# A change to a kernel

A Trainium2 kernel in raw Bass. Each change is traced through the code before it is run; then its result is given, and at the end why.

## The inputs

From the reference program:

~~~python
kernel_name = 'mk_prb_d1_jaxref_r8_b5fa3d'
~~~

The reference program's inputs, by name, type and shape:

~~~text
L0_attn_x: float32 [16, 256, 256]
L0_attn_gamma: float32 [256]
L0_attn_beta: float32 [256]
L0_attn_W1: float32 [128, 256]
L0_attn_b1: float32 [128]
L0_attn_W2: float32 [64, 128]
L0_attn_b2: float32 [64]
L0_attn_W3: float32 [1, 64]
L0_attn_b3: float32 [1]
L0_attn_Wqkv: float32 [192, 256]
L0_attn_bqkv: float32 [192]
L0_attn_Wout: float32 [256, 64]
L0_attn_bout: float32 [256]
L0_ffn_router: float32 [256, 8]
L0_ffn_w_up_gate: float32 [8, 256, 352]
L0_ffn_w_down: float32 [8, 176, 256]
L0_ffn_shared_w_up_gate: float32 [256, 1408]
L0_ffn_shared_w_down: float32 [704, 256]
~~~

## The kernel

This version passes the check below. Parts that the changes do not touch are left out, as marked.

~~~python
import concourse.bass as bass
from concourse import mybir
from contextlib import ExitStack
def lsn_attention_moe_block(
    nc: bass.Bass,
    x_d: bass.AP,
    gamma_d: bass.AP,
    beta_d: bass.AP,
    w1t_d: bass.AP,
    b1_d: bass.AP,
    w2t_d: bass.AP,
    b2_d: bass.AP,
# ... lines 13 to 24 left out
):
# ... lines 26 to 30 left out
    AX = mybir.AxisListType.X
    ds = bass.ds
    P = 128
    NB, S, D = x_d.shape
    DC = D // P
    NT = NB * S // P
    HALVES = S // P
    F1, G2 = w2t_d.shape
    KD = woutt_d.shape[0]
    HEADS, HD = 32, KD // 32
    TOPK = max(1, int(S * 0.1))
    ROUNDS = (TOPK + 7) // 8
    EPS = 1e-5
    SCALE = float(HD) ** -0.5
    E = router_d.shape[1]
    TOKENS = NB * S
    CAP = -(-TOKENS * 2 * 5 // (E * 4))
    SLOTS = E * CAP
    I = wdn_d.shape[1]
# ... lines 50 to 54 left out
    UNIT = 4
    STEP_ROWS = 2 * UNIT
    STEPS = P // STEP_ROWS
    BSTEPS = HALVES * STEPS
    R1 = 4
    R2 = 4
    NPE = CAP // P
# ... lines 62 to 67 left out
    kv_dram = nc.dram_tensor("kv_rows", (TOKENS, 2 * KD), f32, kind="Internal").ap()
    slot_dram = nc.dram_tensor("slot_inputs", (SLOTS, D), f32, kind="Internal").ap()
    yslot_dram = nc.dram_tensor("slot_outputs", (SLOTS, D), f32, kind="Internal").ap()
    ctx = ExitStack()
    with ctx:
# ... lines 73 to 78 left out
        qao = sb("qao", [P, NT, KD])
        w1t = sb("w1t", [P, DC, F1])
        wqkvt = sb("wqkvt", [P, DC, 3 * KD])
        router = sb("router", [P, DC, E])
# ... lines 83 to 89 left out
        bqkv = sb("bqkv", [P, 3 * KD])
# ... lines 91 to 93 left out
        ones = sb("ones", [P, P])
        iota8 = sb("iota8", [P, E])
        batch_row = sb("batch_row", [P, NB])
        route_w = sb("route_w", [P, NT, 2])
        slot_get = sb("slot_get", [P, NT, 2], u32)
        slot_put = sb("slot_put", [P, NT * 2], u32)
        ARENA = 31392
        arena = sb("arena", [P, ARENA])
        arena_at = nc.sbuf_base - 4 * ARENA
        taken = [0]
        def halves(name, n, *dims):
            pair = []
            for half in ("high", "low"):
                pair.append(nc.alloc_sbuf_tensor_at(f"{name}_{half}", [P, *dims], f32r, offset=arena_at + 4 * taken[0]))
                part(n)
            return pair
        def part(n, *dims):
            at = taken[0]
            taken[0] = at + n
            assert taken[0] <= ARENA
            view = arena[:, at:at + n]
            if len(dims) == 1:
                return view.rearrange("p (a b) -> p a b", a=dims[0])
            if len(dims) == 2:
                return view.rearrange("p (a b c) -> p a b c", a=dims[0], b=dims[1])
            return view
        hneg = part(TOKENS)
        hb = part(TOKENS)
        rows_base = taken[0]
        r1 = part(R1 * STEP_ROWS * S, R1, STEP_ROWS)
        r2 = part(R2 * 2 * 512, R2)
        attn_base = taken[0]
        kvg = part(2 * TOPK * 2 * KD, 2, TOPK)
        prod = part(TOPK * KD, TOPK)
        sc = part(TOPK * HEADS, TOPK)
        pv = part(TOPK * KD, TOPK)
        z0 = part(S)
        z1 = part(S)
        pair_end = taken[0]
        top8 = sb("top8", [P, ROUNDS, 8])
        idx8 = sb("idx8", [P, ROUNDS, 8], u32)
        gidx = sb("gidx", [P, 2, ROUNDS * 8], u32)
        smax = sb("smax", [P, HEADS])
        sden = sb("sden", [P, HEADS])
        srec = sb("srec", [P, HEADS])
        aosum = sb("aosum", [P, KD])
        taken[0] = rows_base
        xn1s = part(HALVES * D, HALVES)
# ... lines 142 to 153 stand in the diff
        logits = part(NT * E, NT)
        best = part(NT * E, NT)
        besti = part(NT * E, NT).bitcast(u32)
        expert = part(NT * 2, NT)
        dlog = part(NT)
        edlog = part(NT)
        eden = part(NT)
        hot = [part(NT * E, NT) for _ in range(2)]
        hots = part(NT * E, NT)
        filled = part(NT * E, NT)
        base = part(NT * E, NT)
        hotpos = [part(NT * E, NT) for _ in range(2)]
        pos = part(NT * 2, NT)
        posc = part(NT * 2, NT)
        slotf = part(NT * 2, NT)
        over = part(NT * 2, NT)
        valid = part(NT * 2, NT)
        assert taken[0] <= attn_base + 2 * TOPK * 2 * KD
        taken[0] = 0
        xe = [part(2 * D, 2) for _ in range(GPE)]
        wug = part(DC * 2 * I, DC)
        wdn = part(2 * D, 2)
        wug_r, wdn_r = [], []
        for i in range(2):
            wug_r.append(halves(f"wug{i}", DC * 2 * I, DC, 2 * I))
            wdn_r.append(halves(f"wdn{i}", 2 * D, 2, D))
            if i == 0:
                assert taken[0] <= 2 * TOKENS
        xTe_r = [halves(f"xTe{i}", DC * 256, DC, 256) for i in range(2)]
        sge = [part(2 * 256, 2) for _ in range(2)]
        hTe_r = [halves(f"hTe{i}", 2 * 256, 2, 256) for i in range(2)]
        oute = [part(2 * D, 2) for _ in range(2)]
        experts_end = taken[0]
        swug = part(DC * 2 * J, DC)
        swdn = part((JC + 1) * D, JC + 1)
        assert taken[0] <= attn_base
        taken[0] = attn_base
# ... lines 191 to 193 left out
        taken[0] = 0
# ... lines 195 to 199 left out
        aos = part(CT * KD, CT)
        assert taken[0] <= experts_end
# ... lines 202 to 204 left out
        ps = ctx.enter_context(nc.psum_tensor("ps", [P, 8, 512], f32))
        ps_t1 = ps[:, 0, :].rearrange("p (c s) -> p c s", c=DC)
        ps_t2 = ps[:, 1, :].rearrange("p (c s) -> p c s", c=DC)
        ps_h = ps[:, 2, 0:S]
        ps_qkv = ps[:, 3, :].rearrange("p (h n) -> p h n", h=HALVES)
        ps_logit = ps[:, 4, 0:HALVES * E].rearrange("p (h n) -> p h n", h=HALVES)
        ps_before = ps[:, 7, 0:NT * E].rearrange("p (t e) -> p t e", e=E)
        ps_count = ps[:, 7, NT * E:2 * NT * E].rearrange("p (t e) -> p t e", e=E)
# ... lines 213 to 219 left out
        def ps_sim(h):
            return ps[:, 6 + h, 0:S]
# ... lines 222 to 234 left out
        ln_step = [sem(f"ln{r + 1}_step") for r in range(2)]
# ... lines 236 to 244 left out
        qkv_ready = sem("qkv_ready")
        qkv_saved = sem("qkv_saved")
        kv_stored = sem("kv_stored")
        staged = sem("staged")
        xT1_kept = sem("xT1_kept")
        slots_zeroed = sem("slots_zeroed")
        route_step = sem("route_step")
        hot_ready = sem("hot_ready")
        dlog_ready = sem("dlog_ready")
        exp_routed = sem("exp_routed")
        counts_ready = sem("counts_ready")
        route_done = sem("route_done")
# ... lines 257 to 305 left out
        START = 1
        started = [*ln_step, logits_ready, logits_saved, t1_ready, t2_ready, xT1s_ready, xn2T_ready, h_saved, qkv_ready, qkv_saved, kv_stored,
# ... lines 308 to 310 left out
        LN = [4 * HALVES + 1, 3 * HALVES + 1]
# ... lines 312 to 314 left out
        GROUPS = STEPS // 2
        def dve_rows(s):
            return 6 if s % STEPS < 4 else 5
        passed = {name: sem(f"{name}_passed") for name in ("dve", "pe", "pool")}
        def wait_alone(eng, name, what, value):
            eng.wait_ge(what, value)
            eng.sem_inc(passed[name], 1)
# ... lines 322 to 332 left out
        def _(sp):
# ... lines 334 to 336 left out
            for s in started:
                sp.sem_inc(s, START)
# ... lines 339 to 362 left out
            def store_batch(b):
                sp.dma_start(zv[:, ds(b, 1), :].rearrange("p k n -> p (k n)"), zeros).then_inc(slots_zeroed, 16)
                sp.wait_ge(qkv_saved, START + b * 2 + 2)
                sp.dma_start(kv_dram[ds(b * S, S), :].rearrange("(h p) n -> p h n", p=P), kvs)\
                  .then_inc(kv_stored, 16)
# ... lines 368 to 373 left out
            sp.wait_ge(route_done, 1)
            sp.wait_ge(ln_step[0], START + NB * LN[0])
            def stage(b):
                sp.dma_start(xstage[:, :, :], xn1[:, ds(b * HALVES, HALVES), :]).then_inc(staged, 16)
                sp.dma_start(istage[:, :], slot_put[:, ds(b * (HALVES * 2), HALVES * 2)]).then_inc(staged, 16)
# ... lines 379 to 384 left out
            def expert_rows(dram, j, g):
                return dram[ds((j * 2 + g // GPE) * CAP, CAP), :].rearrange("(p n) d -> p n d", p=P)[:, 2 * (g % GPE):2 * (g % GPE) + 2, :]
# ... lines 387 to 414 left out
            sp.dma_start(swdn[0:KD, JC, :], woutt_d).then_inc(shared_loaded, 16)
            sp.dma_start(swdn[KD:KD + TAIL, JC, :], swdn_d[JC * P:J, :]).then_inc(shared_loaded, 16)
            expert_pair(0, True, False)
            with sp.Fori(1, E // 2 - 1) as j:
                expert_pair(j, False, False)
            expert_pair(E // 2 - 1, False, True)
            for g in (GB - 2, GB - 1):
                store_group(E // 2 - 1, g)
            sp.wait_ge(xt_done, GB * (E // 2))
# ... lines 424 to 434 left out
        def _(pool):
# ... lines 436 to 439 left out
            nc.gpsimd.memset(ones[:, :], 1.0).then_inc(made, 1)
            nc.gpsimd.memset(neg_half, -0.5).then_inc(made, 1)
            pool.wait_ge(made, 6)
            nc.gpsimd.affine_select(out=ident[:, :], in_=ident[:, :], compare_op=ALU.not_equal, fill=1.0, base=0,
                                    pattern=[[-1, P]], channel_multiplier=1).then_inc(made, 1)
            nc.gpsimd.affine_select(out=earlier[:, :], in_=earlier[:, :], compare_op=ALU.is_gt, fill=0.0, base=0,
                                    pattern=[[1, P]], channel_multiplier=-1).then_inc(made, 1)
            nc.gpsimd.iota(iota8[:, :], pattern=[[1, E]], base=0, channel_multiplier=0,
                           allow_small_or_imprecise_dtypes=True).then_inc(made, 1)
            nc.gpsimd.iota(batch_row[:, :], pattern=[[S, NB]], base=0, channel_multiplier=0,
                           allow_small_or_imprecise_dtypes=True).then_inc(made, 1)
            def inverse_root(b, r):
                pool.wait_ge(ln_step[r], START + b * LN[r] + (2 * HALVES + 1))
                nc.gpsimd.tensor_tensor(rstd[:, r, :], veps[:, r, :], neg_half, ALU.pow).then_inc(rstd_ready[r], 1)
# ... lines 454 to 458 left out
            pool.wait_ge(kv_stored, START + 16 * NB)
            pool.wait_ge(slots_zeroed, 16 * NB)
            def scatter_tile(b, h):
                if h == 0:
                    wait_alone(pool, "pool", staged, b * 32 + 32)
                for k in range(2):
                    pool.indirect_dma_start(
                        out=slot_dram, out_offset=bass.IndirectOffsetOnAxis(ap=istage[:, 2 * h + k:2 * h + k + 1], axis=0),
                        in_=xstage[:, h, :], in_offset=None, bounds_check=SLOTS - 1, oob_is_err=False).then_inc(scattered, 16)
            def gather_tile(t, h, first):
                wait_alone(pool, "pool", sim_copied, t + 1)
                nc.gpsimd.affine_select(out=z0, in_=z0, compare_op=ALU.not_equal, fill=0.0, base=P * h,
                                        pattern=[[-1, S]], channel_multiplier=1).then_inc(diag_cleared, 1)
# ... lines 472 to 482 left out
                nc.gpsimd.tensor_tensor(prod, kvg[:, h, :, 0:KD],
                                        qao[:, ds(t, 1), :].to_broadcast([P, TOPK, KD]), ALU.mult)\
# ... lines 485 to 494 left out
            def split(parts, high_done, low_done, before):
                for i, (w, high, low) in enumerate(parts):
                    nc.gpsimd.tensor_copy(high, w).then_inc(high_done, 1)
                    wait_alone(pool, "pool", high_done, before + (i + 1))
                    nc.gpsimd.tensor_tensor(low, w, high.bitcast(f32), ALU.subtract).then_inc(low_done, 1)
                    wait_alone(pool, "pool", low_done, before + (i + 1))
            with pool.Fori(2, E // 2) as j:
# ... lines 502 to 513 left out
            with pool.Fori(0, NCH) as c:
# ... lines 515 to 517 left out
                nc.gpsimd.tensor_tensor(xT_r[1][:, :, :], xT1[:, :, ds(c * (CT * P), CT * P)], xT_r[0][:, :, :].bitcast(f32),
                                        ALU.subtract).then_inc(xT_split, 1)
                pool.wait_ge(down_done, GB * (E // 2))
                pool.wait_ge(y_stored[0], 16 * GB // 2 * (E // 2))
                pool.wait_ge(y_stored[1], 16 * GB // 2 * (E // 2))
# ... lines 523 to 525 left out
                nc.gpsimd.tensor_copy(ysidx[:, :, :], slot_get[:, ds(c * CT, CT), :]).then_inc(ysidx_ready, 1)
# ... lines 527 to 533 left out
                nc.gpsimd.tensor_tensor(resid, resid, xn1[:, ds(c * CT, CT), :], ALU.add).then_inc(resid_ready, 1)
                pool.wait_ge(resid_ready, c * 2 + 1)
                nc.gpsimd.tensor_tensor(resid, resid, bout[:, :].unsqueeze(1).to_broadcast([P, CT, D]), ALU.add)\
                    .then_inc(resid_ready, 1)
        @block.tensor
        def _(pe):
            pe.wait_ge(consts_loaded, CONSTS)
            pe.wait_ge(made, 10)
            def transpose_first(b):
                pe.wait_ge(ln_step[0], START + b * LN[0] + (LN[0] - HALVES))
# ... lines 544 to 556 left out
            def transpose_second(b):
                pe.wait_ge(ln_step[1], START + b * LN[1] + LN[1])
# ... lines 559 to 563 left out
            def project(b):
# ... lines 565 to 570 left out
                for h in range(HALVES):
                    for c in range(DC):
                        last = nc.tensor.matmul(ps_qkv[:, h, 0:3 * KD], xn2T[:, c, h * P:(h + 1) * P], wqkvt[:, c, :],
                                                start=(c == 0), stop=(c == DC - 1))
                last.then_inc(qkv_ready, 1)
            transpose_first(0)
            router_logits(0)
            with pe.Fori(0, NB - 1) as b:
                transpose_first(b + 1)
                transpose_second(b)
                router_logits(b + 1)
                project(b)
            transpose_second(NB - 1)
            project(NB - 1)
            pe.wait_ge(h_saved, START + 2 * NB)
            pe.wait_ge(qkv_saved, START + 2 * NB)
            def count_choices():
                pe.wait_ge(hot_ready, 1)
                hv = hots.rearrange("p t e -> p (t e)")
                nc.tensor.matmul(ps[:, 7, 0:NT * E], earlier[:, :], hv, start=True, stop=True)
                nc.tensor.matmul(ps[:, 7, NT * E:2 * NT * E], ones[:, :], hv, start=True, stop=True).then_inc(counts_ready, 1)
            def layer2(b, s, first):
                pe.wait_ge(r1_dve, b * BSTEPS + (s + 1))
                pe.wait_ge(r1_act, b * BSTEPS + (s + 1))
                if not (first and s < PS2):
                    pe.wait_ge(r2_done, b * BSTEPS + (ps2_before(s) + 1))
                for u in range(2):
                    for v in range(2):
                        last = nc.tensor.matmul(ps_l2(s)[v * G2:(v + 1) * G2, u, :], w2t[:, :],
                                                r1[:, s % R1, 4 * u + 2 * v:4 * u + 2 * v + 2, :], start=True, stop=True)
                last.then_inc(l2_done, 1)
            def layer3(steps, s):
                pe.wait_ge(r2_done, steps)
                q, h = s % STEPS // 2, s // STEPS
                for a in range(2):
                    for c in range(4):
                        at = 32 - (UNIT * q + a)
                        last = nc.tensor.matmul(ps_sim(h)[32 * c:32 * c + 32, :], w3win[:, at:at + 32],
                                                r2[:, (s - 1 + c // 2) % R2, 512 * (c % 2) + a * S:512 * (c % 2) + (a + 1) * S],
                                                start=(q == 0 and a == 0), stop=(q == GROUPS - 1 and a == 1))
                last.then_inc(l3_done, 1)
# ... lines 612 to 618 stand in the diff
                    if s == 1 and not first:
                        layer3(b * BSTEPS, BSTEPS - 1)
                    elif s % 2 == 1 and s > 1:
                        if s % STEPS == 3 and not first:
                            pe.wait_ge(sim_copied, b * HALVES + (s // STEPS - 1))
                        layer3(b * BSTEPS + (s - 1), s - 2)
            pair_batch(0, True)
            with pe.Fori(1, NB) as b:
                pair_batch(b, False)
            layer3(NB * BSTEPS, BSTEPS - 1)
            def products(to, weights, moving, first, last_one):
                for i, (a, b) in enumerate(((0, 0), (0, 1), (1, 0))):
                    mm = nc.tensor.matmul(to, weights[a], moving[b], start=(first and i == 0), stop=(last_one and i == 2))
                return mm
            def transpose_slots(j, g, first):
                if first and g < 2:
                    pe.wait_ge(sim_copied, NT - 1 + g)
                else:
                    pe.wait_ge(xt_low, j * GB + (g - 1))
                pe.wait_ge(xe_loaded[g % GPE], j * 32 + (g // GPE + 1) * 16)
                for n in range(2):
                    for c in range(DC):
                        last = nc.tensor.transpose(ps_xt(g)[:, c, n * P:(n + 1) * P],
                                                   xe[g % GPE][:, n, c * P:(c + 1) * P], ident[:, :])
                last.then_inc(xt_done, 1)
            def gate_up(j, g, first):
                i = g // GPE
                if g % GPE == 0:
                    pe.wait_ge(we_low, j * 6 + (3 * i + 3))
                pe.wait_ge(xt_low, j * GB + (g + 1))
                if not (first and g < 2):
                    pe.wait_ge(mul_done, j * GB + (g - 1))
                for to, col, w in ((ps_gate(g), 0, IM), (ps_up(g), IM, IM), (ps_tail(g), 2 * IM, 2 * TAIL)):
                    for c in range(DC):
# ... lines 653 to 674 left out
            with pe.Fori(1, E // 2) as j:
                expert_pair(j, False)
            down(E // 2 - 1, GB - 1, False)
            pe.wait_ge(shared_split, 4)
            pe.wait_ge(down_copied, GB * (E // 2))
            with pe.Fori(0, NCH) as c:
                pe.wait_ge(xT_split, c * 2 + 2)
                for m in range(JC + 1):
                    if m == JC:
                        pe.wait_ge(ao_fetched, c + 1)
                        wait_alone(pe, "pe", aoT_low, START + c)
                        for n in range(CT):
                            last = nc.tensor.transpose(ps[0:KD, 4, n * P:(n + 1) * P], aos[:, n, :], ident[:, :])
# ... lines 688 to 690 left out
                    for bank, at in ((2 * (m % 2), m * P), (2 * (m % 2) + 1, (JC + m) * P)) if m < JC else ((5, 2 * JC * P),):
                        for k in range(DC):
                            last = products(ps[:, bank, :], [w[:, k, at:at + P] for w in swug_r], [x[:, k, :] for x in xT_r],
# ... lines 694 to 701 left out
                pe.wait_ge(comb_step, START + c * CS)
                pe.wait_ge(slow_done, c * (JC + 1) + (JC - 1))
                for n in (0, 2):
                    down(n, range(JC - 1))
                pe.wait_ge(slow_done, c * (JC + 1) + JC)
                for n in (0, 2):
                    down(n, (JC - 1,))
                pe.wait_ge(slow_done, (c + 1) * (JC + 1))
                pe.wait_ge(aoT_low, START + c + 1)
                for n in (0, 2):
                    down(n, (JC,))
                for n in (1, 3):
                    down(n, range(JC + 1))
        def step_rows(s):
            return [32 * (2 * (s % 2) + k // UNIT) + UNIT * (s % STEPS // 2) + k % UNIT for k in range(STEP_ROWS)]
        @block.scalar
        def _(act):
            act.wait_ge(consts_loaded, CONSTS)
            def keep_first(b):
                act.wait_ge(t1_ready, START + b + 1)
                act.wait_ge(logits_ready, START + b)
                nc.scalar.activation(xT1s, ps_t1, ACT.Copy).then_inc(xT1s_ready, 1)
                nc.scalar.activation(xT1[:, :, ds(b * S, S)], ps_t1, ACT.Copy).then_inc(xT1_kept, 1)
            def keep_second(b):
                act.wait_ge(t2_ready, START + b + 1)
                act.wait_ge(qkv_ready, START + b)
                for c in range(DC):
                    nc.scalar.activation(xn2T[:, c, :], ps_t2[:, c, :], ACT.Identity, scale=gamma[:, c:c + 1],
                                         bias=beta[:, c:c + 1]).then_inc(xn2T_ready, 1)
                act.wait_ge(h_ready, b + 1)
                nc.scalar.activation(hneg[:, ds(b * S, S)], ps_h, ACT.Copy, scale=-1.0).then_inc(h_saved, 1)
                nc.scalar.activation(hb[:, ds(b * S, S)], ps_h, ACT.Identity, bias=b1[:, 0:1]).then_inc(h_saved, 1)
            keep_first(0)
            with act.Fori(0, NB - 1) as b:
# ... lines 736 to 743 stand in the diff
                if not (first and s < R1):
                    act.wait_ge(l2_done, b * BSTEPS + (s - R1 + 1))
                rows = step_rows(s)
                for k in range(dve_rows(s), STEP_ROWS):
                    at = b * S + ((s // STEPS) * P + rows[k])
                    last = nc.scalar.activation(r1[:, s % R1, k, :], hneg[:, ds(b * S, S)], ACT.Relu, bias=hb[:, ds(at, 1)])
# ... lines 750 to 755 stand in the diff
            def copy_sim(t, h, first):
                act.wait_ge(l3_done, t * GROUPS + GROUPS)
                if not first:
                    act.wait_ge(topk_step, t * TS)
                nc.scalar.activation(z0, ps_sim(h), ACT.Identity, bias=b3[:, 0:1]).then_inc(sim_copied, 1)
            def exp_scores(t):
                act.wait_ge(attn_step, t * AS + 3)
                nc.scalar.activation(sc, sc, ACT.Exp, scale=SCALE).then_inc(exp_ready, 1)
            def pair_batch(b, first):
# ... lines 765 to 771 stand in the diff
                        copy_sim(b * HALVES + (h - 1), 1 - h, first)
                    if not (first and s == 0):
                        relu2(b * BSTEPS + s, (s - 1) % BSTEPS, None if first and s - 1 < R2 else b * (BSTEPS // 2) + ((s - 1) // 2 - 1))
                    if s % STEPS == 10 and not first:
                        exp_scores(b * HALVES + (h - 2))
            pair_batch(0, True)
            with act.Fori(1, NB) as b:
                pair_batch(b, False)
            relu2(NB * BSTEPS, BSTEPS - 1, NB * (BSTEPS // 2) - 2)
            act.wait_ge(r1_dve, NB * BSTEPS)
            def weights_high(e):
                act.wait_ge(we_loaded, (e + 1) * 48)
                if e >= 2:
                    act.wait_ge(down_done, (e - 1) * GPE)
                for w, high, low in expert_weights(e % 2):
                    nc.scalar.activation(high, w, ACT.Copy).then_inc(we_high, 1)
            def slots_high(j, g, first):
                act.wait_ge(xt_done, j * GB + (g + 1))
                if not (first and g < 2):
                    act.wait_ge(gu_done, j * GB + (g - 1))
                nc.scalar.activation(xTe_r[g % 2][0][:, :, :], ps_xt(g), ACT.Copy).then_inc(xt_high, 1)
            def copy_down(j, g, first):
                act.wait_ge(down_done, j * GB + (g + 1))
                if not (first and g < 2):
                    act.wait_ge(y_stored[g % 2], j * (GB // 2 * 16) + g // 2 * 16)
                nc.scalar.activation(oute[g % 2], ps_down(g), ACT.Copy).then_inc(down_copied, 1)
            def expert_pair(j, peeled):
                first = peeled and j == 0
                if not first:
                    slots_high(j, 0, first)
                for g in range(GB):
                    if g < GB - 1 and not (first and g == 0):
                        slots_high(j, g + 1, first)
# ... lines 805 to 820 left out
                        exp_scores(NT - 1)
            weights_high(0)
            copy_sim(NT - 1, 1, False)
            for g in range(2):
                slots_high(0, g, True)
            exp_scores(NT - 2)
            for j in range(2):
                expert_pair(j, True)
            with act.Fori(2, E // 2) as j:
                expert_pair(j, False)
            copy_down(E // 2 - 1, GB - 1, False)
            act.wait_ge(down_done, GB * (E // 2))
            with act.Fori(0, NCH) as c:
                def high(m):
                    rows = slice(0, P) if m < JC else slice(KD, KD + TAIL)
                    act.wait_ge(smul_done, c * (JC + 1) + (m + 1))
                    nc.scalar.activation(hTs_r[0][rows, m, :], sgs[m % 2][rows], ACT.Copy).then_inc(shigh_done, 1)
                act.wait_ge(sdown_done, START + c * CT)
                for m in range(JC + 1):
                    if m == JC:
                        act.wait_ge(aoT_done, START + c + 1)
                        nc.scalar.activation(hTs_r[0][0:KD, JC, :], ps[0:KD, 4, :], ACT.Copy).then_inc(aoT_high, 1)
                    act.wait_ge(sgu_done, START + c * (JC + 1) + (m + 1))
                    if m >= 2:
                        act.wait_ge(slow_done, c * (JC + 1) + (m - 1))
                    if m < JC:
                        nc.scalar.activation(sgs[m % 2], ps[:, 2 * (m % 2), :], ACT.Silu).then_inc(ssilu_done, 1)
                    else:
                        nc.scalar.activation(sgs[m % 2][KD:KD + TAIL], ps[0:TAIL, 5, :], ACT.Silu).then_inc(ssilu_done, 1)
                    if m:
                        high(m - 1)
                high(JC)
        @block.vector
# ... lines 854 to 871 stand in the diff
                for h in range(HALVES):
                    nc.vector.tensor_scalar((xn2s if r else xn1s)[:, h, :], tokens(b, h), mv[:, r, h, 0:1],
                                            rstd[:, r, h:h + 1], ALU.subtract, ALU.mult).then_inc(ln_step[r], 1)
            def normalize_in_place(b):
                for h in range(HALVES):
                    nc.vector.tensor_scalar(tokens(b, h), tokens(b, h), mv[:, 0, h, 0:1], rstd[:, 0, h:h + 1],
                                            ALU.subtract, ALU.mult).then_inc(ln_step[0], 1)
            def save_logits(b):
                dve.wait_ge(logits_ready, START + b + 1)
                nc.vector.tensor_copy(logits[:, ds(b * HALVES, HALVES), :], ps_logit).then_inc(logits_saved, 1)
            def save_projections(b):
                dve.wait_ge(qkv_ready, START + b + 1)
                nc.vector.tensor_tensor(qao[:, ds(b * HALVES, HALVES), :], ps_qkv[:, :, 0:KD],
                                        bqkv[:, 0:KD].unsqueeze(1).to_broadcast([P, HALVES, KD]), ALU.add).then_inc(qkv_saved, 1)
                dve.wait_ge(kv_stored, START + b * 16)
                nc.vector.tensor_tensor(kvs, ps_qkv[:, :, KD:3 * KD],
# ... lines 888 to 900 stand in the diff
                normalize_in_place(b + 1)
            both_layernorms(0)
            dve.wait_ge(consts_loaded, CONSTS)
# ... lines 904 to 910 stand in the diff
            save_projections(NB - 1)
            steps = [0]
            def link(ins):
# ... lines 914 to 963 stand in the diff
                if not (first and s < R1):
                    dve.wait_ge(l2_done, b * BSTEPS + (s - R1 + 1))
            def relu1_rows(b, s, ks):
                rows = step_rows(s)
                for k in ks:
                    at = b * S + ((s // STEPS) * P + rows[k])
                    row = nc.vector.tensor_scalar(r1[:, s % R1, k, :], hneg[:, ds(b * S, S)], hb[:, ds(at, 1)], 0.0, ALU.add, ALU.max)
                    if k == dve_rows(s) - 1:
                        row.then_inc(r1_dve, 1)
            zs = [z0, z1, z0, z1]
            def topk_max(t, r):
                if r == 0:
                    wait_alone(dve, "dve", diag_cleared, t + 1)
                else:
                    wait_alone(dve, "dve", topk_step, t * TS + 3 * r)
                nc.vector.max(top8[:, r, :], zs[r]).then_inc(topk_step, 1)
            def topk_find(t, r):
                wait_alone(dve, "dve", topk_step, t * TS + (3 * r + 1))
                if r < ROUNDS - 1:
                    nc.vector.match_replace(zs[r + 1], top8[:, r, :], zs[r], LOWEST).then_inc(topk_step, 1)
                nc.vector.max_index(idx8[:, r, :], top8[:, r, :], zs[r]).then_inc(topk_step, 1)
            def topk_rows(t, h, b, r):
                dve.wait_ge(topk_step, t * TS + min(3 * r + 3, TS))
                nc.vector.tensor_scalar(gidx[:, h, 8 * r:8 * r + 8], idx8[:, r, :], batch_row[:, ds(b, 1)], None, ALU.add)\
                    .then_inc(idx_ready, 1)
            def attention(t, h, a):
                n = t * AS
                if a == 0:
                    dve.wait_ge(prod_ready, t + 1)
                    nc.vector.tensor_tensor(sc.rearrange("p r h -> p (r h)"),
                                            prod.rearrange("p r (h d) -> p (r h) d", d=2)[:, :, 0],
                                            prod.rearrange("p r (h d) -> p (r h) d", d=2)[:, :, 1], ALU.add).then_inc(attn_step, 1)
                elif a == 1:
                    dve.wait_ge(attn_step, n + 1)
                    nc.vector.tensor_reduce(smax[:, :], sc.rearrange("p r h -> p h r"), AX, ALU.max).then_inc(attn_step, 1)
                elif a == 2:
                    dve.wait_ge(attn_step, n + 2)
                    nc.vector.tensor_tensor(sc, sc, smax[:, :].unsqueeze(1).to_broadcast([P, TOPK, HEADS]), ALU.subtract)\
                        .then_inc(attn_step, 1)
                elif a == 3:
                    dve.wait_ge(exp_ready, t + 1)
                    nc.vector.tensor_reduce(sden[:, :], sc.rearrange("p r h -> p h r"), AX, ALU.add).then_inc(attn_step, 1)
                elif a == 4:
                    dve.wait_ge(attn_step, n + 4)
                    nc.vector.reciprocal(srec[:, :], sden[:, :]).then_inc(attn_step, 1)
                elif a == 5:
                    nc.vector.tensor_tensor(pv.rearrange("p r (h d) -> p r h d", d=2),
                                            kvg[:, h, :, KD:2 * KD].rearrange("p r (h d) -> p r h d", d=2),
                                            sc.unsqueeze(3).to_broadcast([P, TOPK, HEADS, 2]), ALU.mult).then_inc(attn_step, 1)
                elif a == 6:
                    dve.wait_ge(attn_step, n + 6)
                    nc.vector.tensor_reduce(aosum[:, :], pv.rearrange("p r k -> p k r"), AX, ALU.add).then_inc(attn_step, 1)
                elif a == 7:
                    dve.wait_ge(attn_step, n + 7)
                    nc.vector.tensor_tensor(qao[:, ds(t, 1), :].rearrange("p o (h d) -> p (o h) d", d=2),
                                            aosum[:, :].rearrange("p (h d) -> p h d", d=2),
                                            srec[:, :].unsqueeze(2).to_broadcast([P, HEADS, 2]), ALU.mult).then_inc(attn_step, 1)
            AT = {7: (0,), 8: (1,), 9: (2,), 13: (3,), 14: (4, 5), 15: (6, 7)}
            TOP = 6
            def pair_batch(b, first):
                for s in range(BSTEPS):
                    h, s16 = s // STEPS, s % STEPS
                    r = s16 - TOP
# ... lines 1027 to 1036 stand in the diff
                        topk_max(prev, r)
                    if topk and r:
                        topk_rows(prev, 1 - h, prev_b, r - 1)
                    for a in () if first else AT.get(s16, ()):
                        attention(b * HALVES + (h - 2), h, a)
                    relu1_rows(b, s, range(2, n))
                    if topk and r < ROUNDS:
                        topk_find(prev, r)
            pair_batch(0, True)
            with dve.Fori(1, NB) as b:
                pair_batch(b, False)
            def weights_low(e):
                for i, (w, high, low) in enumerate(expert_weights(e % 2)):
                    dve.wait_ge(we_high, 3 * e + (i + 1))
                    nc.vector.tensor_tensor(low, w, high.bitcast(f32), ALU.subtract).then_inc(we_low, 1)
            def slots_low(j, g):
                dve.wait_ge(xt_high, j * GB + (g + 1))
                nc.vector.tensor_tensor(xTe_r[g % 2][1][:, :, :], ps_xt(g), xTe_r[g % 2][0][:, :, :].bitcast(f32), ALU.subtract)\
                    .then_inc(xt_low, 1)
            def gate_times_up(j, g):
                dve.wait_ge(silu_done, j * GB + (g + 1))
                for (rows, h, high, low), up in zip(expert_activations(g), (ps_up(g), ps_tail(g)[TAIL:2 * TAIL])):
                    last = nc.vector.tensor_tensor(h, h, up, ALU.mult)
                last.then_inc(mul_done, 1)
            def activations_low(j, g):
                dve.wait_ge(h_high, j * GB + (g + 1))
                for rows, h, high, low in expert_activations(g):
                    last = nc.vector.tensor_tensor(low, h, high.bitcast(f32), ALU.subtract)
                last.then_inc(h_low, 1)
            EAT = [{4: (3, 4), 5: (5,), 6: (6,), 7: (7,)}, {2: (0,), 3: (1,), 4: (2,), 6: (3,), 7: (4, 5), 8: (6,), 9: (7,)}]
            def expert_pair(j, peeled):
                first = peeled and j == 0
                if not first:
                    slots_low(j, 0)
# ... lines 1071 to 1090 left out
            with dve.Fori(2, E // 2) as j:
                expert_pair(j, False)
            with dve.Fori(0, NCH) as c:
                def low(m):
                    rows = slice(0, P) if m < JC else slice(KD, KD + TAIL)
                    dve.wait_ge(shigh_done, c * (JC + 1) + (m + 1))
                    nc.vector.tensor_tensor(hTs_r[1][rows, m, :], sgs[m % 2][rows], hTs_r[0][rows, m, :].bitcast(f32), ALU.subtract)\
                        .then_inc(slow_done, 1)
                dve.wait_ge(sdown_done, START + c * CT)
                for m in range(JC + 1):
                    if m == JC:
                        dve.wait_ge(aoT_high, c + 1)
                        nc.vector.tensor_tensor(hTs_r[1][0:KD, JC, :], ps[0:KD, 4, :], hTs_r[0][0:KD, JC, :].bitcast(f32), ALU.subtract)\
                            .then_inc(aoT_low, 1)
                    dve.wait_ge(ssilu_done, c * (JC + 1) + (m + 1))
                    rows, bank = (slice(0, P), 2 * (m % 2) + 1) if m < JC else (slice(KD, KD + TAIL), 5)
                    nc.vector.tensor_tensor(sgs[m % 2][rows], sgs[m % 2][rows], ps[rows, bank, :], ALU.mult)\
# ... lines 1108 to 1113 left out
                for n in range(CT):
                    dve.wait_ge(sdown_done, START + c * CT + (n // 2 + 3))
                    nc.vector.scalar_tensor_tensor(fin[:, n, :], ys[:, n, 0, :], route_w[:, ds(c * CT + n, 1), 0:1].rearrange("p a b -> p (a b)"),
                                                   ps[:, 6 + n // 2, (n % 2) * D:(n % 2 + 1) * D], ALU.mult, ALU.add)\
                        .then_inc(comb_step, 1)
                for n in range(CT):
                    dve.wait_ge(comb_step, START + c * CS + (n + 1))
                    nc.vector.scalar_tensor_tensor(fin[:, n, :], ys[:, n, 1, :], route_w[:, ds(c * CT + n, 1), 1:2].rearrange("p a b -> p (a b)"),
                                                   fin[:, n, :], ALU.mult, ALU.add).then_inc(comb_step, 1)
                dve.wait_ge(resid_ready, c * 2 + 2)
                for n in range(CT):
                    dve.wait_ge(comb_step, START + c * CS + (CT + n + 1))
                    nc.vector.tensor_tensor(fin[:, n, :], fin[:, n, :], resid[:, n, :], ALU.add).then_inc(comb_step, 1)
# ... lines 1127 to 1158 left out
~~~

## The check

Each version is built for the chip and then run in the instruction-level simulator with its race detector on. The run must end, and the outputs must be finite and agree with the reference within bounds. A version can fail by a data race, a semaphore race, a deadlock, NaN or inf, wrong values, a read of memory that it has not written, or a refusal by the build. The simulator fills memory that was never written with NaN and refuses most reads of bytes that still belong to an earlier tile.

## Change 1, to the kernel above

~~~diff
--- before.py
+++ after.py
@@ -142,12 +142,13 @@
         xn2s = part(HALVES * D, HALVES)
         xT1s = part(DC * S, DC)
         xn2T = part(DC * S, DC)
-        kvs = part(HALVES * 2 * KD, HALVES)
         stats = part(2 * HALVES * 6, 2, HALVES)
         mv = part(2 * HALVES * 2, 2, HALVES)
         veps = part(2 * HALVES, 2)
         rstd = part(2 * HALVES, 2)
         neg_half = part(HALVES)
+        taken[0] = rows_base + R1 * STEP_ROWS * S
+        kvs = part(HALVES * 2 * KD, HALVES)
         zeros = part(SLOTS // P * D // NB)
         assert taken[0] <= attn_base
         taken[0] = attn_base + TOPK * 2 * KD
@@ -612,7 +613,7 @@
             def pair_batch(b, first):
                 for s in range(BSTEPS):
                     layer2(b, s, first)
-                    if first and s == 8:
+                    if first and s == 12:
                         count_choices()
                     if first and s == STEPS:
                         pe.wait_ge(route_done, 1)
@@ -736,8 +737,6 @@
                 keep_first(b + 1)
                 keep_second(b)
             keep_second(NB - 1)
-            act.wait_ge(slots_zeroed, 16 * NB)
-            act.wait_ge(kv_stored, START + 16 * NB)
             act.wait_ge(h_saved, START + 2 * NB)
             act.wait_ge(xT1_kept, START + NB)
             def relu1(b, s, first):
@@ -750,6 +749,9 @@
                 last.then_inc(r1_act, 1)
             def relu2(steps, s, wait_group):
                 act.wait_ge(l2_done, steps)
+                if wait_group is None and s == 0:
+                    act.wait_ge(slots_zeroed, 16 * NB)
+                    act.wait_ge(kv_stored, START + 16 * NB)
                 if wait_group is not None:
                     act.wait_ge(l3_done, wait_group)
                 nc.scalar.activation(r2[:, s % R2, :].rearrange("p (u n) -> p u n", u=2), ps_l2(s), ACT.Relu, bias=b2[:, 0:1]).then_inc(r2_done, 1)
@@ -765,7 +767,7 @@
                 for s in range(BSTEPS):
                     h = s // STEPS
                     relu1(b, s, first)
-                    if first and s == 8:
+                    if first and s == 9:
                         act.wait_ge(dlog_ready, 1)
                         nc.scalar.activation(edlog, dlog, ACT.Exp).then_inc(exp_routed, 1)
                     if s % STEPS == 3 and not (first and h == 0):
@@ -854,18 +856,20 @@
         def _(dve):
             def tokens(b, h):
                 return xn1[:, ds(b * HALVES + h, 1), :].rearrange("p o d -> p (o d)")
-            def statistics(b, r):
-                at = START + b * LN[r]
-                dve.wait_ge(ln_step[r], at)
-                if r:
-                    dve.wait_ge(ln_step[0], START + (b + 1) * LN[0])
+            def statistics(*which):
+                for b, r in which:
+                    dve.wait_ge(ln_step[r], START + b * LN[r])
+                    if r:
+                        dve.wait_ge(ln_step[0], START + (b + 1) * LN[0])
+                    for h in range(HALVES):
+                        nc.vector.bn_stats(stats[:, r, h, :], tokens(b, h)).then_inc(ln_step[r], 1)
                 for h in range(HALVES):
-                    nc.vector.bn_stats(stats[:, r, h, :], tokens(b, h)).then_inc(ln_step[r], 1)
-                for h in range(HALVES):
-                    wait_alone(dve, "dve", ln_step[r], at + (HALVES + h))
-                    nc.vector.bn_aggr(mv[:, r, h, :], stats[:, r, h, :]).then_inc(ln_step[r], 1)
-                dve.wait_ge(ln_step[r], at + 2 * HALVES)
-                nc.vector.tensor_scalar(veps[:, r, :], mv[:, r, :, 1], EPS, None, ALU.add).then_inc(ln_step[r], 1)
+                    for b, r in which:
+                        wait_alone(dve, "dve", ln_step[r], START + b * LN[r] + (HALVES + h))
+                        nc.vector.bn_aggr(mv[:, r, h, :], stats[:, r, h, :]).then_inc(ln_step[r], 1)
+                for b, r in which:
+                    dve.wait_ge(ln_step[r], START + b * LN[r] + 2 * HALVES)
+                    nc.vector.tensor_scalar(veps[:, r, :], mv[:, r, :, 1], EPS, None, ALU.add).then_inc(ln_step[r], 1)
             def normalize(b, r):
                 dve.wait_ge(rstd_ready[r], b + 1)
                 dve.wait_ge(t2_ready if r else t1_ready, START + b)
@@ -888,13 +892,12 @@
                                         bqkv[:, KD:3 * KD].unsqueeze(1).to_broadcast([P, HALVES, 2 * KD]), ALU.add)\
                     .then_inc(qkv_saved, 1)
             dve.wait_ge(x_loaded, 16)
-            statistics(0, 0)
+            statistics((0, 0))
             normalize(0, 0)
             normalize_in_place(0)
             def both_layernorms(b):
                 dve.wait_ge(x_loaded, b * 16 + 32)
-                statistics(b + 1, 0)
-                statistics(b, 1)
+                statistics((b + 1, 0), (b, 1))
                 normalize(b + 1, 0)
                 normalize(b, 1)
                 save_logits(b)
@@ -904,7 +907,7 @@
             with dve.Fori(1, NB - 1) as b:
                 both_layernorms(b)
                 save_projections(b - 1)
-            statistics(NB - 1, 1)
+            statistics((NB - 1, 1))
             normalize(NB - 1, 1)
             save_logits(NB - 1)
             save_projections(NB - 2)
@@ -914,50 +917,56 @@
                 steps[0] += 1
                 ins.then_inc(route_step, 1)
                 dve.wait_ge(route_step, steps[0])
-            def route_choose():
-                for t in range(NT):
-                    nc.vector.max(best[:, t, :], logits[:, t, :]).then_inc(route_step, 1)
-                steps[0] = NT
-                dve.wait_ge(route_step, NT)
-                link(nc.vector.tensor_tensor(dlog.rearrange("p (t o) -> p t o", o=1), best[:, :, 1:2], best[:, :, 0:1], ALU.subtract))
-                dve.sem_inc(dlog_ready, 1)
-                for t in range(NT):
-                    nc.vector.max_index(besti[:, t, :], best[:, t, :], logits[:, t, :]).then_inc(route_step, 1)
-                steps[0] += NT
-                dve.wait_ge(route_step, steps[0])
-                link(nc.vector.tensor_copy(expert, besti[:, :, 0:2]))
-                for k in range(2):
-                    link(nc.vector.tensor_tensor(hot[k], iota8[:, :].unsqueeze(1).to_broadcast([P, NT, E]),
-                                                 expert[:, :, k:k + 1].to_broadcast([P, NT, E]), ALU.is_equal))
-                nc.vector.tensor_tensor(hots, hot[0], hot[1], ALU.add).then_inc(hot_ready, 1)
-            def route_place():
-                dve.wait_ge(exp_routed, 1)
-                link(nc.vector.tensor_scalar(eden, edlog, 1.0, None, ALU.add))
+            ROUTED = NT // 4
+            def route(s):
+                if 2 <= s < 6:
+                    for t in range((s - 2) * ROUTED, (s - 1) * ROUTED):
+                        nc.vector.max(best[:, t, :], logits[:, t, :]).then_inc(route_step, 1)
+                        steps[0] += 1
+                if s == 6:
+                    dve.wait_ge(route_step, steps[0])
+                    link(nc.vector.tensor_tensor(dlog.rearrange("p (t o) -> p t o", o=1), best[:, :, 1:2], best[:, :, 0:1], ALU.subtract))
+                    dve.sem_inc(dlog_ready, 1)
+                if 6 <= s < 10:
+                    for t in range((s - 6) * ROUTED, (s - 5) * ROUTED):
+                        nc.vector.max_index(besti[:, t, :], best[:, t, :], logits[:, t, :]).then_inc(route_step, 1)
+                        steps[0] += 1
+                if s == 10:
+                    dve.wait_ge(route_step, steps[0])
+                    link(nc.vector.tensor_copy(expert, besti[:, :, 0:2]))
+                    for k in range(2):
+                        link(nc.vector.tensor_tensor(hot[k], iota8[:, :].unsqueeze(1).to_broadcast([P, NT, E]),
+                                                     expert[:, :, k:k + 1].to_broadcast([P, NT, E]), ALU.is_equal))
+                    nc.vector.tensor_tensor(hots, hot[0], hot[1], ALU.add).then_inc(hot_ready, 1)
                 w0 = route_w[:, :, 0:1].rearrange("p t o -> p (t o)")
                 w1 = route_w[:, :, 1:2].rearrange("p t o -> p (t o)")
-                link(nc.vector.reciprocal(w0, eden))
-                link(nc.vector.tensor_tensor(w1, w0, edlog, ALU.mult))
-                dve.wait_ge(counts_ready, 1)
-                for e in range(E):
-                    link(nc.vector.tensor_tensor_scan(filled[:, :, e], ones[:, 0:NT], ps_count[:, :, e], 0.0, ALU.mult, ALU.add))
-                link(nc.vector.tensor_tensor(base, filled, ps_count, ALU.subtract))
-                link(nc.vector.tensor_tensor(base, base, ps_before, ALU.add))
-                for k in range(2):
-                    link(nc.vector.tensor_tensor(hotpos[k], hot[k], base, ALU.mult))
-                    link(nc.vector.tensor_reduce(pos[:, :, k], hotpos[k], AX, ALU.add))
-                link(nc.vector.tensor_scalar(posc, pos, float(CAP - 1), None, ALU.min))
-                link(nc.vector.tensor_scalar(valid, pos, float(CAP), None, ALU.is_lt))
-                link(nc.vector.tensor_scalar(over, pos, float(CAP), float(2 * SLOTS), ALU.is_ge, ALU.mult))
-                link(nc.vector.scalar_tensor_tensor(slotf, expert, float(CAP), posc, ALU.mult, ALU.add))
-                link(nc.vector.tensor_copy(slot_get[:, :, :], slotf))
-                link(nc.vector.tensor_tensor(slot_put[:, :].rearrange("p (t k) -> p t k", k=2), slotf, over, ALU.add))
-                link(nc.vector.tensor_tensor(route_w[:, :, :], route_w[:, :, :], valid, ALU.mult))
-                dve.sem_inc(route_done, 1)
+                if s == 11:
+                    dve.wait_ge(exp_routed, 1)
+                    link(nc.vector.tensor_scalar(eden, edlog, 1.0, None, ALU.add))
+                    link(nc.vector.reciprocal(w0, eden))
+                    link(nc.vector.tensor_tensor(w1, w0, edlog, ALU.mult))
+                if s == 13:
+                    dve.wait_ge(counts_ready, 1)
+                    for e in range(E):
+                        link(nc.vector.tensor_tensor_scan(filled[:, :, e], ones[:, 0:NT], ps_count[:, :, e], 0.0, ALU.mult, ALU.add))
+                if s == 14:
+                    link(nc.vector.tensor_tensor(base, filled, ps_count, ALU.subtract))
+                    link(nc.vector.tensor_tensor(base, base, ps_before, ALU.add))
+                    for k in range(2):
+                        link(nc.vector.tensor_tensor(hotpos[k], hot[k], base, ALU.mult))
+                        link(nc.vector.tensor_reduce(pos[:, :, k], hotpos[k], AX, ALU.add))
+                if s == 15:
+                    link(nc.vector.tensor_scalar(posc, pos, float(CAP - 1), None, ALU.min))
+                    link(nc.vector.tensor_scalar(valid, pos, float(CAP), None, ALU.is_lt))
+                    link(nc.vector.tensor_scalar(over, pos, float(CAP), float(2 * SLOTS), ALU.is_ge, ALU.mult))
+                    link(nc.vector.scalar_tensor_tensor(slotf, expert, float(CAP), posc, ALU.mult, ALU.add))
+                    link(nc.vector.tensor_copy(slot_get[:, :, :], slotf))
+                    link(nc.vector.tensor_tensor(slot_put[:, :].rearrange("p (t k) -> p t k", k=2), slotf, over, ALU.add))
+                    link(nc.vector.tensor_tensor(route_w[:, :, :], route_w[:, :, :], valid, ALU.mult))
+                    dve.sem_inc(route_done, 1)
             dve.wait_ge(made, 10)
             dve.wait_ge(qkv_saved, START + 2 * NB)
             dve.wait_ge(logits_saved, START + NB)
-            dve.wait_ge(slots_zeroed, 16 * NB)
-            dve.wait_ge(kv_stored, START + 16 * NB)
             dve.wait_ge(h_saved, START + 2 * NB)
             dve.wait_ge(xT1_kept, START + NB)
             def relu1_begin(b, s, first):
@@ -1027,10 +1036,8 @@
                     topk = 0 <= r <= ROUNDS and not (first and h == 0)
                     prev, prev_b = b * HALVES + (h - 1), b if h else b - 1
                     n = dve_rows(s)
-                    if first and s == 4:
-                        route_choose()
-                    if first and s == 10:
-                        route_place()
+                    if first and s < STEPS:
+                        route(s)
                     relu1_begin(b, s, first)
                     relu1_rows(b, s, range(2))
                     if topk and r < ROUNDS:
~~~

### Trace

1. Diff inventory.
   - Arena: `kvs` leaves the spot after `xn2T`. `kvs` and `zeros` now start at `rows_base + R1 * STEP_ROWS * S`.
   - PE: `count_choices()` moves from s 8 to s 12 (bank 7, `hot_ready`, `counts_ready`).
   - ACT preamble: loses the waits on `slots_zeroed` and `kv_stored`. These reappear inside `relu2` when `wait_group is None and s == 0`.
   - ACT: the routing exp moves from s 8 to s 9 (`dlog_ready`, `exp_routed`).
   - DVE `statistics(*which)`: interleaves two layernorms over `stats`, `mv`, `veps` and `ln_step`. Its callers change with it.
   - DVE: `route_choose`/`route_place` become `route(s)`, called at every s < STEPS of the first batch.
   - DVE preamble: loses the same two waits.

2. Shapes. `ps_t1` is one 512-word bank viewed as DC x S. TOPK = 25 would match S = 256, giving D = 256, DC = 2, HALVES = 2. `best[:, t, :]` takes a max of 8, so E = 8. HEADS 32 with `d=2` gives KD = 64. Bank 7 holds 2*NT*E words, so NT <= 32. With NT = 32, NB = 16, CAP = 1280 and SLOTS = 10240. STEPS = 16 and BSTEPS = 32.

3. Arena, relative to `rows_base`. r1 is 4*8*256 = 8192 words at 0..8191. r2 is 4096 words at 8192..12287. The temporaries are `xn1s` 0..511, `xn2s` 512..1023, `xT1s` 1024..1535 and `xn2T` 1536..2047. Then come `stats` 2048..2095, `mv` 8 words, `veps` 4, `rstd` 4 and `neg_half` 2. `kvs` is 256 words at 8192..8447, and `zeros` is 10240/128*256/16 = 1280 words at 8448..9727. The assertion `taken[0] <= attn_base` (12288) holds, so the build accepts the layout.

4. Can r2 be overwritten while `kvs` or `zeros` are still being read by DMA? The only r2 writer is `relu2` on ACT. Its first call is at s = 1 of `pair_batch(0, True)`: `relu2(1, 0, None)`. There `wait_group` is None and s is 0, so both new waits run before the write. The full multiples of 16 (16*NB, START+16*NB) mean that all data has moved, as the Trainium skill's DMA page states. Later `relu2` calls follow on ACT's queue. PE only reads r2 after `r2_done`. This half of the relocation is covered.

5. Do the scatter and gather still see stored rows? Pool itself waits `kv_stored, START + 16 * NB` and `slots_zeroed, 16 * NB`, so dropping DVE's waits does not expose the DRAM tensors.

6. What else did the removed ACT waits carry? `kv_stored` at START+16*NB follows SP's `qkv_saved` wait for the last batch. That in turn follows DVE's wait for `qkv_ready` START+NB, which PE raises on the last matmul of `project(NB - 1)`. The old wait therefore proved that PE had finished reading `xn2T`. What remains on ACT before `relu1` is `h_saved, START + 2 * NB` and `xT1_kept, START + NB`, and both are ACT's own increments.

7. Does `h_saved` still prove it? `keep_second(15)` waits `qkv_ready, START + 15`, which only covers `project(14)`. It writes `xn2T`, then waits `h_ready, 16`, then raises `h_saved`. The start of `project` is left out, so the exact line that increments `h_ready` is not visible. The matmuls printed at the end of `project` are
   `nc.tensor.matmul(ps_qkv[:, h, 0:3 * KD], xn2T[:, c, ...], wqkvt[:, c, :], ...)`
   and they carry only `last.then_inc(qkv_ready, 1)`. The `ps_h` product must be in the omitted part before them, so `h_ready` says nothing about these four later reads. TensorE completes in program order, but an earlier matmul's semaphore does not cover a later one.

8. Does ACT's first r1 write hit those bytes? `dve_rows(0)` is 6, so ACT takes k = 6 and 7 of slot 0. `r1[:, 0, 6, :]` is words 6*256 = 1536..1791, and k = 7 is 1792..2047. That is exactly `xn2T`, c = 0 and c = 1. `if not (first and s < R1)` skips the `l2_done` wait at s = 0. In ACT's `pair_batch`, `relu1(0, 0, True)` comes before any `relu2`, so the relocated `kv_stored` wait comes only after both `relu1(0,0)` and `relu1(0,1)`. Nothing orders ACT's write of 1536..2047 after PE's reads in `project(15)`.

9. Could DVE order them indirectly? DVE keeps `qkv_saved, START + 2 * NB`, so its own rows are safe. ACT does not wait for anything DVE does after that point before writing slot 0. The `hneg` and `hb` inputs are ACT's own. The pair stays unordered whatever the durations.

10. `statistics((b + 1, 0), (b, 1))`. With b = 0, r = 0 waits START+9 (LN[0] = 9) and raises `ln_step[0]` by 2. r = 1 waits START on its own semaphore and START+9 on `ln_step[0]`, which is already met. The aggregates wait +2 and +3, and the veps op waits +4. Each r has its own rows of `stats`, `mv` and `veps`, and the totals per r are unchanged at 5. Pool waits +5. For b = 14 the offsets repeat the same way, and the last single call `(15, 1)` needs START+16*9, already reached. This closes.

11. Routing schedule. ROUTED = 8: maxima of t 0..31 run at s 2..5, and s 6 waits 32. The indices run at s 6..9, and s 10 waits for 65. `hot_ready` is raised at s 10, before DVE's relu rows 10. PE asks at s 12, after `layer2(12)`. ACT's exp at s 9 needs DVE s 6, and DVE s 11 needs ACT s 9. DVE s 13 needs PE's count after `layer2(12)`, whose rows DVE issued at s 12. No cycle arises. Bank 7 is reused for `ps_sim(1)` only after `route_done`, raised at s 15 and awaited by PE at s == STEPS.

12. Routing scratch starts at attn_base+3200 and totals 3040 words, inside the second half of `kvg`. Tile 1's gather comes in the next batch, long after s 15. The first half of `kvg` is not touched. This is sound.

13. Weighing. The new home of `kvs`/`zeros`, the statistics interleave and the route split all hold. The fault is the lost transitive order. ACT's `relu1(0, 0)` writes `r1[:, 0, 6:8]` over `xn2T` while the query/key/value matmuls of `project(NB - 1)` may still read it. It is unordered on every schedule. A race detector should report it ahead of any wrong value. The forecast is a data race.

Verdict before the run: it fails with a data race (chance of passing: 6 in 100).

### Result

The version failed with a data race.

~~~text
RaceCondition: Single-core race (core 0)
WRITE(arena) without proper synchronization with prior op READ(arena) which is PE instruction #285, but this WRITE is only synchronized with PE instructions through #284.
Prior Instruction I-1348 :  PE Matmult wait:S[qkv_saved]>=31 out=[dt.float32@ps_set+1536:[[4096, 128], [1, 192]]] in=[dt.float32@wqkvt_set:[[384, 128], [1, 192]], dt.float32@arena_set+9728:[[31392, 128], [1, 128]]] start_tensor_calc=True stop_tensor_calc=False tile_size=(128, 128) tile_position=(0, 0) 
Current Instruction I-3266 : ACT Activation wait:S[xT1_kept]>=17 out=[dt.float32@arena_set+9728:[[31392, 128], [1, 256]]] in=[dt.float32@arena_set:[[31392, 128], [1, 256]], dt.float32@arena_set+4130:[[31392, 128], [1, 1]], 1, 0] func=ActivationFunctionType.Relu 
~~~

## Trying a fix

Steps 6 to 8 found this: I-3266 is `relu1(0, 0)` at k = 6 (+9728 = 8192 + 1536, bias +4130 = row 34), and I-1348 is the first `ps_qkv` matmul of `project(NB - 1)`. ACT's preamble must wait for all NB `qkv_ready` increments.

~~~diff
--- before.py
+++ after.py
@@ -738,4 +738,5 @@
                 keep_second(b)
             keep_second(NB - 1)
+            act.wait_ge(qkv_ready, START + NB)
             act.wait_ge(h_saved, START + 2 * NB)
             act.wait_ge(xT1_kept, START + NB)
~~~

`qkv_ready` at START + NB is raised by the last read of `xn2T`, and PE completes matmuls in order, so both ACT rows of slot 0 follow all of them. `project(NB - 1)` needs nothing that ACT does later, so no cycle arises, and the count is the one DVE already awaits. Slots 1 to 3 put ACT's rows beyond `neg_half`, and `relu2` keeps its DMA waits. A second lost order in a left-out part is the remaining risk, and a small one. Chance of passing: 91 in 100.

The patched version passed the check.

The run confirms that the added wait closes the race and shows no second fault in the simulator; the patched version was not run on a chip. The patch cures the fault: `qkv_ready` at START + NB follows the last read of `xn2T`. It gives up only the overlap of ACT's first r1 rows with the end of `project(NB - 1)`. The waits on the stores and the zeroing stay in `relu2`. No run tested the other hunks alone.

## Why change 1 failed

The deciding rule, from the Trainium skill's overview, is that engines run independently and are ordered only by semaphores. Before the change, ACT's preamble wait on `kv_stored` reached PE's last matmul through SP and DVE. The reading matmul itself waits for DVE's `qkv_saved` 31, so ACT could truly arrive first and corrupt the projections on a chip (not run).

The trace in hindsight. The forecast was right. Steps 6 to 8 decided it, and they hold. Step 3 has one false count: `stats` is `2 * HALVES * 6` = 24 words, so it fills 2048..2071 past `rows_base`, not 2048..2095. Nothing in the verdict rests on it. Recounted and right: 3040 scratch words, `route_step` 65 at s 10, LN[0] = 9, and `zeros` ending at 9727 past `rows_base`.

Step 7 rested on left-out lines of `project`, inferring that `h_ready` comes before the `ps_qkv` matmuls. The message fits this, with ordering through #284 but not #285; that #284 is the `ps_h` matmul is likely, not shown. Step 2 inferred its shapes; the stride 384, the 192 columns and the address 9728 agree with them. The pass of the patched version bears out the closures of steps 4, 5, 10, 11 and 12 in the simulator only.

To carry over. When a semaphore wait is moved later because its named buffer moved, list the other engines' reads and writes that it ordered transitively, and check that each aliased buffer written before its new place is still ordered, directly or through other waits, after the earlier accesses to those bytes.
